# A change to a kernel

A Trainium2 kernel in raw Bass. Each change is traced through the code before it is run; then its result is given, and at the end why.

## The inputs

From the reference program:

~~~python
kernel_name = 'mk_decoder_preln_d1_seqx_r4_25f238'
~~~

The reference program's inputs, by name, type and shape:

~~~text
x: float32 [16, 128, 512]
ctx_2048: float32 [16, 128, 512]
mask_BxS2_bk0: bool [16, 128]
L0_attn_Wq: float32 [512, 512]
L0_attn_bq: float32 [512]
L0_attn_Wk: float32 [512, 512]
L0_attn_bk: float32 [512]
L0_attn_Wv: float32 [512, 512]
L0_attn_bv: float32 [512]
L0_attn_Wo: float32 [512, 512]
L0_attn_bo: float32 [512]
L0_attn_alibi_slopes: float32 [16]
L0_ffn_gate_w: float32 [512, 1536]
L0_ffn_up_w: float32 [512, 1536]
L0_ffn_down_w: float32 [1536, 512]
L0_ffn_gate_scale: float32 [1536]
L0_ffn_up_scale: float32 [1536]
L0_ffn_down_scale: float32 [512]
~~~

## The kernel

This version passes the check below. Parts that the changes do not touch are left out, as marked.

~~~python
from contextlib import ExitStack
import concourse.bass as bass
from concourse import mybir
B, S, D, H, F = 16, 128, 512, 16, 1536
HD = D // H
P = 128
KT = D // P
GT = 4
G = B // GT
TG = GT * S
HG = H // 4
FT = F // P
EPS = 1e-5
CAP = 30.0
X_SCALE = float(D) ** -0.5
NEG = 1e30
UNBOUNDED = 3e38
EXPONENT_BITS = 0x7F800000
MIN_NORMAL = 2.0 ** -6
ROUNDER = 1.5 * 2.0 ** 20
OVERFLOWS = 2.0 ** 128 / 464.0
ALU = mybir.AluOpType
ACT = mybir.ActivationFunctionType
AX = mybir.AxisListType
F32 = mybir.dt.float32
F32R = mybir.dt.float32r
U32 = mybir.dt.uint32
I32 = mybir.dt.int32
U8 = mybir.dt.uint8
Q_BANK, K_BANK, S_BANK, C_BANK, E_BANK = 0, 1, 2, 6, 7
T2_BANK, RO_BANK, XS_BANK, PT_BANK = 2, 3, 4, 5
F_BANK = 7
Q_BUFS = 6
SLABS = 3 * FT
GU_SLABS = 2 * FT
PLACES = (4, 5, 10, 11, 0, 1, 6, 7, 2, 3, 8, 9)
DOWN_FIRST = 8
ROUNDED = ((0, 2, 2, 2),) + ((4, 3, 0, 2),) * (G - 1)
FLAGGED = ((0, 0, 3, 2),) + ((3, 4, 0, 2),) * (G - 1)
PREPARED = ((0, 3, 2, 2),) + ((4, 3, 0, 2),) * (G - 1)
FIRST, REST, ALL = slice(0, P), slice(P, D), slice(0, D)
W_PARTS = ((0, FIRST), (1, FIRST), (0, REST), (1, REST), (2, ALL), (3, ALL))
V_PART, WO_PART = 4, 5
def slabs_at(table, g, hg):
    first = sum(map(sum, table[:g])) + sum(table[g][:hg])
    return range(first, first + table[g][hg])
def slabs_after(table):
    return range(sum(map(sum, table)), SLABS)
def build(nc, x, memT, mem, mask, wT, small, bv, bo, gate_w, up_w, down_w, down_s, out):
    quantized = nc.dram_tensor("quantized", [SLABS, P, 512], F32).ap()
    with ExitStack() as ctx:
        def sb(name, shape, dt, where=ctx):
            return where.enter_context(nc.sbuf_tensor(name, shape, dt))
        def sem(name):
            return ctx.enter_context(nc.semaphore(name))
        bank = [ctx.enter_context(nc.psum_tensor(f"bank{n}", [P, 512], F32)) for n in range(8)]
        x_res = sb("x_res", [P, B, D], F32)
        xn2 = sb("xn2", [P, GT, D], F32)
        identity = sb("identity", [P, P], F32)
        bn = [sb(f"bn{n}", [P, GT, 6], F32) for n in range(2)]
        mv = [sb(f"mv{n}", [P, GT, 2], F32) for n in range(2)]
        var_eps = [sb(f"var_eps{n}", [P, GT], F32) for n in range(2)]
        rstd = [sb(f"rstd{n}", [P, GT], F32) for n in range(2)]
        minus_half = sb("minus_half", [P, GT], F32)
        shift = sb("shift", [P, GT], F32)
        small_c = sb("small_c", [P, 3 * HG + 2 * FT], F32)
        bq_c, bk_c, slope_p = (small_c[:, n * HG:(n + 1) * HG] for n in range(3))
        gate_c, up_c = (small_c[:, 3 * HG + n * FT:3 * HG + (n + 1) * FT] for n in range(2))
        half_gate = sb("half_gate", [P, FT], F32)
        fuse_c = sb("fuse_c", [P, FT], F32)
        ones = sb("ones", [P, P], F32)
        sums_to = sb("sums_to", [P, GT, HD], F32)
        rec = sb("rec", [P, S], F32)
        flags = sb("flags", [P, GU_SLABS], F32)
        flag = sb("flag", [P, 1], F32)
        valid = sb("valid", [P, GT], F32)
        x_bias = sb("x_bias", [P, 2], F32)
        x_den = sb("x_den", [P, 2], F32)
        x_rec = sb("x_rec", [P, 2], F32)
        x_w = sb("x_w", [P, 2], F32)
        part_i = sb("part_i", [P, 1], I32)
        bits_i = sb("bits_i", [P, 2], I32)
        odd = sb("odd", [P, 2], F32)
        even = sb("even", [P, 2], F32)
        minus_odd = sb("minus_odd", [P, 1], F32)
        slope_lo = sb("slope_lo", [P, HG], F32)
        slope_part = sb("slope_part", [P, HG], F32)
        in_left = sb("in_left", [P, HG], F32)
        in_right = sb("in_right", [P, HG], F32)
        slope_hi = sb("slope_hi", [P, HG], F32R)
        place_n = sb("place_n", [P, S], F32)
        R_WO, R_XT, R_CT, R_END = 12288, 16384, 20480, 24576
        reduced = sb("reduced", [P, R_END], F32R)
        w_hi = reduced[:, 0:6144].rearrange("p (m k n) -> p m k n", m=3, k=KT)
        w_lo = reduced[:, 6144:12288].rearrange("p (m k n) -> p m k n", m=3, k=KT)
        wo_hi = reduced[:, R_WO:R_WO + 2048].rearrange("p (k n) -> p k n", k=KT)
        wo_lo = reduced[:, R_WO + 2048:R_XT].rearrange("p (k n) -> p k n", k=KT)
        xT_hi = reduced[:, R_XT:R_XT + 2048].rearrange("p (k n) -> p k n", k=KT)
        xT_lo = reduced[:, R_XT + 2048:R_CT].rearrange("p (k n) -> p k n", k=KT)
        cT_hi = reduced[:, R_CT:R_CT + 2048].rearrange("p (k n) -> p k n", k=KT)
        cT_lo = reduced[:, R_CT + 2048:R_END].rearrange("p (k n) -> p k n", k=KT)
        gu_w = reduced[:, 0:12288].rearrange("p (f w k n) -> p f w k n", f=FT, w=2, k=KT)
        down_q = reduced[:, R_WO:R_WO + 6144].rearrange("p (f n) -> p f n", f=FT)
        x3 = [(xT_hi, xT_lo)] + [(cT_hi, cT_lo)] * (G - 1)
        att = ExitStack()
        with att:
            xn1 = sb("xn1", [P, GT, D], F32, att)
            qT = sb("qT", [P, TG], F32, att)
            kT = sb("kT", [P, TG], F32, att)
            bias_l = sb("bias_l", [P, HG, S], F32R, att)
            bias_r = sb("bias_r", [P, HG, S], F32R, att)
            bv_b = sb("bv_b", [P, D], F32, att)
            bo_b = sb("bo_b", [P, D], F32, att)
            v = sb("v", [P, GT, D], F32, att)
            probs = sb("probs", [P, 4, GT, S], F32, att)
            ctxT = sb("ctxT", [P, TG], F32, att)
            q_w = sb("q_w", [P, Q_BUFS, 512], F32, att)
            q_m = sb("q_m", [P, 2, 512], F32, att)
            q_j = sb("q_j", [P, 2, 512], F32, att)
            x2T = sb("x2T", [P, KT, S], F32, att)
            memT_sb = sb("memT_sb", [P, GT, KT, S], F32, att)
            mem_sb = sb("mem_sb", [P, GT, D], F32, att)
            mask_u8 = sb("mask_u8", [P, B, S], U8, att)
            mask_cap = sb("mask_cap", [P, GT, S], F32, att)
            x_sc = sb("x_sc", [P, 2, S], F32, att)
            x_pT = sb("x_pT", [P, 2, S], F32, att)
        ffn = ExitStack()
        with ffn:
            tanh_g = sb("tanh_g", [P, 2, TG], F32, ffn)
            silu2 = sb("silu2", [P, 2, TG], F32, ffn)
            fused = sb("fused", [P, 2, TG], F32, ffn)
            f_parts = sb("f_parts", [P, FT, 2, TG], F32R, ffn)
            f_hi, f_lo = f_parts[:, :, 0], f_parts[:, :, 1]
            y_sb = sb("y_sb", [P, 2, D], F32, ffn)
            down_c = sb("down_c", [P, D], F32, ffn)
        raw = [x_res[:, GT * (m + 1):GT * (m + 2), :].rearrange("p i n -> p (i n)") for m in range(3)]
        raw += [memT_sb[:].rearrange("p i k s -> p (i k s)")]
        x_first_loaded = [sem(f"x_first_loaded{n}") for n in range(GT)]
        x_group_loaded = [sem(f"x_group_loaded{g}") for g in range(G)]
        raw_loaded = [sem(f"raw_loaded{n}") for n in range(len(W_PARTS))]
        small_loaded, params_loaded = sem("small_loaded"), sem("params_loaded")
        rstd_made, shift_made = sem("rstd_made"), sem("shift_made")
        consts_made, identity_made, sums_to_made = sem("consts_made"), sem("identity_made"), sem("sums_to_made")
        part_made, place_made, bits_made, bits_cast = sem("part_made"), sem("place_made"), sem("bits_made"), sem("bits_cast")
        slope_step, bias_made = sem("slope_step"), sem("bias_made")
        w_hi_made, w_lo_made = sem("w_hi_made"), sem("w_lo_made")
        fuse_c_made = sem("fuse_c_made")
        bn_done, var_ready, eps_added, rstd_ready, xn_ready = (
            [sem(f"{name}{n}") for n in range(2)]
            for name in ("bn_done", "var_ready", "eps_added", "rstd_ready", "xn_ready"))
        filled = [sem(f"filled{n}") for n in range(8)]
        drained = [sem(f"drained{n}") for n in range(8)]
        xT_hi_ready = sem("xT_hi_ready")
        exped, masked = sem("exped"), sem("masked")
        spread, ctx_hi, ctx_lo = sem("spread"), sem("ctx_hi"), sem("ctx_lo")
        bo_added = sem("bo_added")
        memT_loaded = [sem(f"memT_loaded{n}") for n in range(GT)]
        mem_loaded = [sem(f"mem_loaded{n}") for n in range(GT)]
        mask_step, mask_ready = sem("mask_step"), sem("mask_ready")
        xs_ready, xs_exped, xs_weight = sem("xs_ready"), sem("xs_exped"), sem("xs_weight")
        q_loaded = [sem(f"q_loaded{n}") for n in range(Q_BUFS)]
        q_stored = [sem(f"q_stored{n}") for n in range(Q_BUFS)]
        q_step, q_prepared, q_sum, q_rounded = sem("q_step"), sem("q_prepared"), sem("q_sum"), sem("q_rounded")
        q_over, q_flag, q_flagged, flag_summed = sem("q_over"), sem("q_flag"), sem("q_flagged"), sem("flag_summed")
        gu_loaded = [sem(f"gu_loaded{n}") for n in range(FT)]
        down_loaded, down_late_loaded, down_c_loaded = sem("down_loaded"), sem("down_late_loaded"), sem("down_c_loaded")
        x3_hi_ready, tanh_ready, f_hi_ready, f_lo_ready = (
            sem("x3_hi_ready"), sem("tanh_ready"), sem("f_hi_ready"), sem("f_lo_ready"))
        y_ready = sem("y_ready")
        y_stored = [sem(f"y_stored{n}") for n in range(2)]
        seat = {}
        seated = [0] * 8
        def wait_filled(e, item):
            b, n = seat[item]
            e.wait_ge(filled[b], n + 1)
            return bank[b]
        def wait_drained(e, item):
            b, n = seat[item]
            e.wait_ge(drained[b], n + 1)
        def drain_sem(item):
            return drained[seat[item][0]]
        def token_tile(g, i):
            return x_res[:, g * GT + i, :]
        def wait_rounded(e, n):
            if n < GU_SLABS:
                e.wait_ge(q_rounded, n + 1)
            else:
                e.wait_ge(q_flagged, n - GU_SLABS + 1)
        def stored(n):
            return q_stored[n % Q_BUFS], 16 * (n // Q_BUFS + 1)
        def lane_two(g):
            return G - 1 + g
        block = ctx.enter_context(nc.Block())
        @block.tensor
        def _(pe):
            def take(item, b):
                seat[item] = (b, seated[b])
                if seated[b]:
                    pe.wait_ge(drained[b], seated[b])
                seated[b] += 1
                return bank[b], filled[b]
            def transposes(dst, src):
                for k in range(KT):
                    ins = pe.transpose(dst[:, k * S:(k + 1) * S], src[:, k * P:(k + 1) * P], identity[:])
                return ins
            def products(dst, pairs):
                for n, (stationary, moving) in enumerate(pairs):
                    ins = pe.matmul(dst, stationary, moving, start=(n == 0), stop=(n == len(pairs) - 1))
                return ins
            def turn_x(g, i, b):
                dst, done = take(("N", g, i), b)
                pe.wait_ge(xn_ready[0], g * GT + i + 1)
                transposes(dst, xn1[:, i, :]).then_inc(done, 1)
            def v_proj(g, i, b):
                wait_drained(pe, ("N", g, i))
                if g == 0:
                    pe.wait_ge(w_lo_made, V_PART + 1)
                dst, done = take(("V", g, i), b)
                t = slice(i * S, (i + 1) * S)
                products(dst[:], [p for k in range(KT) for p in (
                    (xT_hi[:, k, t], w_hi[:, 2, k]), (xT_hi[:, k, t], w_lo[:, 2, k]),
                    (xT_lo[:, k, t], w_hi[:, 2, k]))]).then_inc(done, 1)
            def wo_proj(g, i, b):
                pe.wait_ge(ctx_lo, (g + 1) * HG)
                if g == 0:
                    pe.wait_ge(w_lo_made, WO_PART + 1)
                dst, done = take(("WO", g, i), b)
                t = slice(i * S, (i + 1) * S)
                products(dst[:], [p for k in range(KT) for p in (
                    (cT_hi[:, k, t], wo_hi[:, k]), (cT_hi[:, k, t], wo_lo[:, k]),
                    (cT_lo[:, k, t], wo_hi[:, k]))]).then_inc(done, 1)
# ... lines 232 to 297 left out
            def cross(g, k):
                if 0 <= k - 3 < GT:
                    i = k - 3
                    dst, done = take(("RO", g, i), RO_BANK)
                    wait_drained(pe, ("PT", g, i))
                    pe.wait_ge(mem_loaded[i], 16 * (g + 1))
                    pe.matmul(dst[:], x_pT[:, i % 2, :], mem_sb[:, i, :], start=True, stop=True).then_inc(done, 1)
                if 0 <= k - 2 < GT:
                    i = k - 2
                    dst, done = take(("PT", g, i), PT_BANK)
                    pe.wait_ge(xs_exped, g * GT + i + 1)
                    pe.transpose(dst[:, 0:S], x_sc[:, i % 2, :], identity[:]).then_inc(done, 1)
                if 0 <= k - 1 < GT:
                    i = k - 1
                    dst, done = take(("XS", g, i), XS_BANK)
                    wait_drained(pe, ("T2", g, i))
                    pe.wait_ge(memT_loaded[i], 16 * (g + 1))
                    products(dst[:, 0:S], [(x2T[:, k_, :], memT_sb[:, i, k_, :]) for k_ in range(KT)]).then_inc(done, 1)
                if k < GT:
                    dst, done = take(("T2", g, k), T2_BANK)
                    pe.wait_ge(xn_ready[1], g * GT + k + 1)
                    transposes(dst, xn2[:, k, :]).then_inc(done, 1)
            def gate_up(g, f, banks):
                if f == 0:
                    for i in range(GT):
                        wait_drained(pe, ("N", G, i) if g == 0 else ("T3", g, i))
                if g == 0:
                    pe.wait_ge(gu_loaded[f], 16)
                for w, name in ((0, "G"), (1, "U")):
                    dst, done = take((name, g, f), banks[w])
                    products(dst[:], [(gu_w[:, PLACES[f], w, k], part[:, k]) for k in range(KT) for part in x3[g]])\
                        .then_inc(done, 1)
            def turn_x3(g, i, b):
                dst, done = take(("T3", g, i), b)
                pe.wait_ge(xn_ready[1], lane_two(g) * GT + i + 1)
                transposes(dst, xn2[:, i, :]).then_inc(done, 1)
            def down(g, i, b):
                dst, done = take(("D", g, i), b)
                t = slice(i * S, (i + 1) * S)
                for f in range(FT):
                    if i == 0:
                        pe.wait_ge(f_lo_ready, g * FT + f + 1)
                    if g == 0 and i == 0 and f in (0, DOWN_FIRST):
                        pe.wait_ge(down_loaded if f == 0 else down_late_loaded, 16)
                    for n, part in enumerate((f_hi, f_lo)):
                        ins = pe.matmul(dst[:], part[:, f, t], down_q[:, f], start=(f + n == 0), stop=(f + n == FT))
                ins.then_inc(done, 1)
            def flag_sum():
                dst, done = take(("F",), F_BANK)
                pe.wait_ge(flag_summed, 1)
                pe.matmul(dst[:, 0:1], ones[:], flag[:], start=True, stop=True).then_inc(done, 1)
# ... lines 349 to 353 left out
            for g in range(G):
# ... lines 355 to 361 left out
                for i in range(GT):
                    v_proj(g, i, (C_BANK, E_BANK, Q_BANK, K_BANK)[i])
                    if g >= 2 and i != 2:
                        cross(g - 2, (4, 5, None, 6)[i])
                context(g, 0)
                scores(g, 1)
# ... lines 368 to 408 left out
            for g in range(G):
# ... lines 410 to 412 left out
                if g < G - 1:
                    for i in range(GT):
                        turn_x3(g + 1, i, (2, 4, 0, 1)[i] if g == 0 else i)
                for i in range(GT):
                    down(g, i, (5, 6, 7, 2)[i] if g == 0 else 4 + i)
                    if g == i == 0:
                        cross(G - 1, 6)
        @block.sync
        def _(sp):
            x_t = x.rearrange("b s d -> s b d")
            def weights(n):
                m, cols = W_PARTS[n]
                sp.dma_start(raw[m].rearrange("p (k n) -> p k n", k=KT)[:, :, cols],
                             wT[m].rearrange("(k p) n -> p k n", p=P)[:, :, cols]).then_inc(raw_loaded[n], 16)
# ... lines 427 to 438 left out
            def load_slab(n):
# ... lines 440 to 445 left out
                if n < GU_SLABS:
                    src = (gate_w, up_w)[n % 2].rearrange("(k p) (f m) -> f p k m", p=P, m=P)[n // 2]
                    sp.dma_start(dst.rearrange("p (k m) -> p k m", k=KT), src).then_inc(q_loaded[n % Q_BUFS], 16)
                else:
                    src = down_w.rearrange("(f p) n -> f p n", p=P)[n - GU_SLABS]
                    sp.dma_start(dst, src).then_inc(q_loaded[n % Q_BUFS], 16)
            def store_slab(n):
                wait_rounded(sp, n)
                sp.dma_start(quantized[n], q_w[:, n % Q_BUFS, :]).then_inc(q_stored[n % Q_BUFS], 16)
            def load_memT(g, i):
                if g:
                    wait_filled(sp, ("XS", g - 1, i))
                else:
                    sp.wait_ge(w_lo_made, WO_PART + 1)
                sp.dma_start(memT_sb[:, i], memT[g * GT + i].rearrange("(k p) m -> p k m", p=P)).then_inc(memT_loaded[i], 16)
            def load_mem(g, i):
                if g:
                    wait_filled(sp, ("RO", g - 1, i))
                sp.dma_start(mem_sb[:, i, :], mem[g * GT + i]).then_inc(mem_loaded[i], 16)
            def load_gate_up(f):
                for n in (2 * f, 2 * f + 1):
                    sp.wait_ge(*stored(n))
                sp.dma_start(gu_w[:, PLACES[f]].rearrange("p w k n -> p w (k n)").bitcast(F32),
                             quantized[2 * f:2 * f + 2].rearrange("w p n -> p w n")).then_inc(gu_loaded[f], 16)
            for m in range(G - 1):
                sp.wait_ge(w_lo_made, m + 3)
                sp.dma_start(x_res[:, GT * (m + 1):GT * (m + 2), :], x_t[:, GT * (m + 1):GT * (m + 2), :])\
                    .then_inc(x_group_loaded[m + 1], 16)
            for n in range(Q_BUFS):
                load_slab(n)
            def slab_steps(slabs):
                for n in slabs:
                    store_slab(n)
                    load_slab(n + Q_BUFS)
            for g in range(G):
                for hg in range(HG):
                    if hg == 1 and g:
                        for i in range(GT):
                            load_memT(g - 1, i)
                        for i in range(GT):
                            load_mem(g - 1, i)
                    if g == G - 1 and hg == 1:
                        wait_filled(sp, ("V", g, GT - 1))
                        for f in range(4):
                            load_gate_up(f)
                    if g == G - 1 and hg == 3:
                        wait_filled(sp, ("K", g, HG - 1))
                        for f in range(4, FT):
                            load_gate_up(f)
                    slab_steps(slabs_at(ROUNDED, g, hg))
            slab_steps(slabs_after(ROUNDED))
            for i in range(GT):
                load_memT(G - 1, i)
            for i in range(GT):
                load_mem(G - 1, i)
            for n in range(SLABS - Q_BUFS, SLABS):
                sp.wait_ge(*stored(n))
            wait_filled(sp, ("WO", G - 1, GT - 1))
            sp.dma_start(down_q[:, 0:DOWN_FIRST].bitcast(F32),
                         quantized[GU_SLABS:GU_SLABS + DOWN_FIRST].rearrange("f p n -> p f n")).then_inc(down_loaded, 16)
            wait_filled(sp, ("XS", G - 1, GT - 1))
            sp.dma_start(down_c[:], down_s.partition_broadcast(P)).then_inc(down_c_loaded, 16)
            wait_filled(sp, ("U", 0, FT - 1))
            sp.dma_start(down_q[:, DOWN_FIRST:].bitcast(F32),
                         quantized[GU_SLABS + DOWN_FIRST:].rearrange("f p n -> p f n")).then_inc(down_late_loaded, 16)
            for t in range(B):
                sp.wait_ge(y_ready, t + 1)
                sp.dma_start(out[t], y_sb[:, t % 2, :]).then_inc(y_stored[t % 2], 16)
            sp.wait_ge(y_stored[0], 16 * B // 2)
            sp.wait_ge(y_stored[1], 16 * B // 2)
        @block.gpsimd
        def _(pool):
            pool.memset(identity[:], 0.0).then_inc(consts_made, 1)
            pool.memset(ones[:], 1.0).then_inc(consts_made, 1)
            pool.memset(minus_half[:], -0.5).then_inc(consts_made, 1)
            pool.memset(sums_to[:], 0.0).then_inc(consts_made, 1)
            pool.iota(part_i[:], pattern=[[0, 1]], base=0, channel_multiplier=1).then_inc(part_made, 1)
            pool.iota(place_n[:], pattern=[[1, S]], base=0, channel_multiplier=0,
                      allow_small_or_imprecise_dtypes=True).then_inc(place_made, 1)
            pool.wait_ge(consts_made, 4)
            pool.affine_select(out=identity[:], in_=identity[:], compare_op=ALU.not_equal, fill=1.0,
                               base=0, pattern=[[-1, P]], channel_multiplier=1).then_inc(identity_made, 1)
            for i in range(GT):
                pool.memset(sums_to[:, i, i * HD // GT:(i + 1) * HD // GT], 1.0).then_inc(sums_to_made, 1)
            def norm_scale(lane, n):
                scaled = n + (1 if lane else GT)
                pool.wait_ge(var_ready[lane], n * GT + GT)
                pool.tensor_scalar(var_eps[lane][:], mv[lane][:, :, 1], EPS, 1.0, ALU.add, ALU.mult)\
                    .then_inc(eps_added[lane], 1)
                pool.wait_ge(eps_added[lane], scaled)
                pool.tensor_tensor(rstd[lane][:], var_eps[lane][:], minus_half[:], ALU.pow).then_inc(rstd_ready[lane], 1)
            def low_part(g, hg):
                m = g * HG + hg
                pool.wait_ge(ctx_hi, m + 1)
                pool.tensor_tensor(cT_lo[:, hg, :], ctxT[:], cT_hi[:, hg, :].bitcast(F32), ALU.subtract)\
                    .then_inc(ctx_lo, 1)
            def causal(g, hg):
                for j in range(4):
                    pool.wait_ge(exped, (g * HG + hg) * 4 + j + 1)
                    pool.affine_select(out=probs[:, j], in_=probs[:, j], compare_op=ALU.is_ge, fill=0.0,
                                       base=0, pattern=[[0, GT], [1, S]], channel_multiplier=-1).then_inc(masked, 1)
            def round_slabs(slabs):
                for n in slabs:
                    w, m = q_w[:, n % Q_BUFS, :], q_m[:, n % 2, :]
                    pool.wait_ge(q_prepared, n + 1)
                    pool.tensor_tensor(w, w, m, ALU.add).then_inc(q_sum, 1)
                    pool.wait_ge(q_sum, n + 1)
                    pool.tensor_tensor(w, w, m, ALU.subtract).then_inc(q_rounded, 1)
            def flag_slabs(slabs):
                for n in slabs:
                    if n >= GU_SLABS:
                        w = q_w[:, n % Q_BUFS, :]
                        pool.wait_ge(q_flag, n + 1)
                        pool.tensor_tensor(w, w, q_j[:, n % 2, :], ALU.add).then_inc(q_flagged, 1)
            def add_bo(g, i):
                pool.wait_ge(xn_ready[0], (g + 1) * GT)
                pool.tensor_tensor(token_tile(g, i), token_tile(g, i), bo_b[:], ALU.add).then_inc(bo_added, 1)
            pool.wait_ge(bits_cast, 1)
            pool.tensor_scalar(even[:], odd[:], -1.0, 1.0, ALU.mult, ALU.add).then_inc(slope_step, 1)
            pool.tensor_scalar(minus_odd[:], odd[:, 0:1], -1.0, 1.0, ALU.mult, ALU.mult).then_inc(slope_step, 1)
            for i in range(GT):
                pool.wait_ge(eps_added[0], i + 1)
                pool.tensor_tensor(rstd[0][:, i:i + 1], var_eps[0][:, i:i + 1], minus_half[:, i:i + 1], ALU.pow)\
                    .then_inc(rstd_made, 1)
            pool.wait_ge(small_loaded, 16)
            pool.tensor_scalar(slope_hi[:], slope_p[:], 1.0, 1.0, ALU.mult, ALU.mult).then_inc(slope_step, 1)
            pool.wait_ge(slope_step, 3)
            pool.tensor_tensor(slope_lo[:], slope_p[:], slope_hi[:].bitcast(F32), ALU.subtract).then_inc(slope_step, 1)
            pool.tensor_scalar(slope_part[:], slope_hi[:].bitcast(F32), even[:, 1:2], 1.0, ALU.mult, ALU.mult)\
                .then_inc(slope_step, 1)
            pool.wait_ge(slope_step, 5)
            pool.tensor_scalar(slope_lo[:], slope_lo[:], odd[:, 1:2], 1.0, ALU.mult, ALU.mult).then_inc(slope_step, 1)
            pool.wait_ge(slope_step, 6)
            pool.tensor_tensor(slope_part[:], slope_part[:], slope_lo[:], ALU.add).then_inc(slope_step, 1)
            pool.wait_ge(slope_step, 7)
            pool.tensor_scalar(in_left[:], slope_part[:], odd[:, 0:1], 1.0, ALU.mult, ALU.mult).then_inc(slope_step, 1)
            pool.tensor_scalar(in_right[:], slope_part[:], even[:, 0:1], 1.0, ALU.mult, ALU.mult).then_inc(slope_step, 1)
            pool.wait_ge(slope_step, 9)
            pool.wait_ge(place_made, 1)
            for hg in range(HG):
                pool.tensor_scalar(bias_l[:, hg, :], place_n[:], even[:, 0:1], in_left[:, hg:hg + 1], ALU.mult, ALU.add)\
                    .then_inc(bias_made, 1)
                pool.tensor_scalar(bias_r[:, hg, :], place_n[:], minus_odd[:], in_right[:, hg:hg + 1], ALU.mult, ALU.add)\
                    .then_inc(bias_made, 1)
            pool.wait_ge(params_loaded, 16 * 3)
            for g in range(G):
                slabs = slabs_at(ROUNDED, g, 0)
                if g == 0:
                    for i in range(GT):
                        add_bo(g, i)
                else:
                    round_slabs(slabs[:1])
                causal(g, 0)
                if g:
                    low_part(g - 1, 3)
                    norm_scale(0, g + 1)
                    for i in range(2):
                        add_bo(g, i)
                    round_slabs(slabs[1:])
                else:
                    round_slabs(slabs)
                flag_slabs(slabs_at(FLAGGED, g, 0))
                slabs = slabs_at(ROUNDED, g, 1)
                if g:
                    round_slabs(slabs[:1])
                else:
                    norm_scale(0, g + 1)
                causal(g, 1)
                if g == 0:
                    low_part(g, 0)
                    round_slabs(slabs)
                else:
                    for i in range(2, GT):
                        add_bo(g, i)
                    round_slabs(slabs[1:])
                flag_slabs(slabs_at(FLAGGED, g, 1))
                if g:
                    low_part(g, 0)
                if g:
                    norm_scale(1, g - 1)
                slabs = slabs_at(ROUNDED, g, 2)
                round_slabs(slabs[:1])
                causal(g, 2)
                low_part(g, 1)
                round_slabs(slabs[1:])
                flag_slabs(slabs_at(FLAGGED, g, 2))
                slabs = slabs_at(ROUNDED, g, 3)
                round_slabs(slabs[:1])
                causal(g, 3)
                low_part(g, 2)
                round_slabs(slabs[1:])
                flag_slabs(slabs_at(FLAGGED, g, 3))
            def ffn_low(g, f):
                pool.wait_ge(f_hi_ready, g * FT + f + 1)
                pool.tensor_tensor(f_lo[:, f, :], fused[:, f % 2, :], f_hi[:, f, :].bitcast(F32),
                                   ALU.subtract).then_inc(f_lo_ready, 1)
            late, flagged = slabs_after(ROUNDED), slabs_after(FLAGGED)
            ffn_low(0, 0)
            flag_slabs(flagged[:1])
            round_slabs(late[:1])
            ffn_low(0, 1)
            round_slabs(late[1:2])
            low_part(G - 1, 3)
            flag_slabs(flagged[1:2])
            ffn_low(0, 2)
            round_slabs(late[2:])
            flag_slabs(flagged[2:3])
            ffn_low(0, 3)
            flag_slabs(flagged[3:])
            norm_scale(1, G - 1)
            for f in range(4, FT):
                ffn_low(0, f)
                if f == 7:
                    norm_scale(1, lane_two(1))
            for g in range(1, G):
                for f in range(FT):
                    ffn_low(g, f)
                    if f == 6 and g < G - 1:
                        norm_scale(1, lane_two(g + 1))
        @block.scalar
        def _(act):
            def weight_high(n):
                m, cols = W_PARTS[n]
                act.wait_ge(raw_loaded[n], 16)
                dst = w_hi[:, m] if m < 3 else wo_hi
                act.activation(dst[:, :, cols], raw[m].rearrange("p (k n) -> p k n", k=KT)[:, :, cols],
                               ACT.Copy).then_inc(w_hi_made, 1)
            def x_high(g, i):
                src = wait_filled(act, ("N", g, i))
                act.activation(xT_hi[:, :, i * S:(i + 1) * S], src[:].rearrange("p (k s) -> p k s", k=KT),
                               ACT.Copy).then_inc(xT_hi_ready, 1)
            def k_out(g, hg):
                src = wait_filled(act, ("K", g, hg))
                act.activation(kT[:], src[:], ACT.Identity, bias=bk_c[:, hg:hg + 1]).then_inc(drain_sem(("K", g, hg)), 1)
            def q_out(g, hg):
                src = wait_filled(act, ("Q", g, hg))
                act.activation(qT[:], src[:], ACT.Identity, bias=bq_c[:, hg:hg + 1]).then_inc(drain_sem(("Q", g, hg)), 1)
            def tanh(g, hg, j):
                src = wait_filled(act, ("S", g, hg, j))
                act.activation(probs[:, j].rearrange("p i s -> p (i s)"), src[:], ACT.Tanh,
                               scale=1.0 / (float(HD) ** 0.5 * CAP)).then_inc(drain_sem(("S", g, hg, j)), 1)
            def exp(g, hg, j):
                wait_drained(act, ("S", g, hg, j))
                act.activation(probs[:, j], probs[:, j], ACT.Exp, scale=CAP).then_inc(exped, 1)
            def context_high(g, hg):
                if g and hg == 0:
                    wait_filled(act, ("WO", g - 1, GT - 1))
                wait_drained(act, ("C", g, hg))
                act.activation(cT_hi[:, hg, :], ctxT[:], ACT.Copy).then_inc(ctx_hi, 1)
            def flag_slabs(slabs):
                for n in slabs:
                    w, over = q_w[:, n % Q_BUFS, :], q_j[:, n % 2, :]
                    act.wait_ge(q_rounded, n + 1)
                    if n - 2 >= GU_SLABS:
                        act.wait_ge(q_flagged, n - 2 - GU_SLABS + 1)
                    act.activation(over, w, ACT.Copy, scale=OVERFLOWS).then_inc(q_over, 1)
                    act.wait_ge(q_over, n + 1)
                    act.activation(over, over, ACT.Copy, scale=0.0,
                                   accum_out=flags[:, n:n + 1] if n < GU_SLABS else None).then_inc(q_flag, 1)
            def cross(g, k):
                if 0 <= k - 2 < GT:
                    i = k - 2
                    src = wait_filled(act, ("PT", g, i))
                    act.activation(x_pT[:, i % 2, :], src[:, 0:S], ACT.Copy).then_inc(drain_sem(("PT", g, i)), 1)
                if 0 <= k - 1 < GT:
                    n = (k - 1) % 2
                    act.wait_ge(xs_ready, g * GT + k)
                    act.activation(x_sc[:, n, :], x_sc[:, n, :], ACT.Exp, bias=x_bias[:, n:n + 1],
                                   accum_out=x_den[:, n:n + 1]).then_inc(xs_exped, 1)
                if k < GT:
                    src = wait_filled(act, ("T2", g, k))
                    act.activation(x2T[:].rearrange("p k s -> p (k s)"), src[:], ACT.Copy)\
                        .then_inc(drain_sem(("T2", g, k)), 1)
            def norm_first(i):
                act.wait_ge(shift_made, i + 1)
                act.activation(xn1[:, i, :], token_tile(0, i), ACT.Identity, bias=shift[:, i:i + 1],
                               scale=rstd[0][:, i:i + 1]).then_inc(xn_ready[0], 1)
            norm_first(0)
            norm_first(1)
            x_high(0, 0)
            norm_first(2)
            x_high(0, 1)
            norm_first(3)
            weight_high(0)
            x_high(0, 2)
            x_high(0, 3)
            weight_high(1)
            weight_high(2)
            weight_high(3)
            act.wait_ge(small_loaded, 16)
            q_out(0, 0)
            k_out(0, 0)
            weight_high(V_PART)
            for g in range(G):
                flagged = slabs_at(FLAGGED, g, 0)
                for j in range(4):
                    tanh(g, 0, j)
                q_out(g, 1)
                if g >= 2:
                    cross(g - 2, 2)
                exp(g, 0, 0)
                exp(g, 0, 1)
                k_out(g, 1)
                if g >= 2:
                    cross(g - 2, 3)
                exp(g, 0, 2)
                exp(g, 0, 3)
                if g:
                    context_high(g - 1, 3)
                if g == 1:
                    weight_high(WO_PART)
                for k in range(4, 7):
                    flag_slabs(flagged[k - 4:k - 3])
                    if g >= 2:
                        cross(g - 2, k)
                for j in range(4):
                    tanh(g, 1, j)
                q_out(g, 2)
                for j in range(4):
                    exp(g, 1, j)
                k_out(g, 2)
                if g == 0:
                    context_high(g, 0)
                flag_slabs(slabs_at(FLAGGED, g, 1))
                if g:
                    context_high(g, 0)
                for j in range(4):
                    tanh(g, 2, j)
                context_high(g, 1)
                q_out(g, 3)
                for j in range(4):
                    exp(g, 2, j)
                k_out(g, 3)
                for i in range(GT):
                    x_high(g + 1, i)
                flag_slabs(slabs_at(FLAGGED, g, 2))
                if g < G - 1:
                    for j in range(4):
                        tanh(g, 3, j)
                    q_out(g + 1, 0)
                    exp(g, 3, 0)
                    exp(g, 3, 1)
                    if g:
                        cross(g - 1, 0)
                    exp(g, 3, 2)
                    exp(g, 3, 3)
                    k_out(g + 1, 0)
                    if g:
                        cross(g - 1, 1)
                    context_high(g, 2)
                    flag_slabs(slabs_at(FLAGGED, g, 3))
            def x3_high(g):
                for i in range(GT):
                    src = wait_filled(act, ("T3", g, i))
                    act.activation(cT_hi[:, :, i * S:(i + 1) * S], src[:].rearrange("p (k s) -> p k s", k=KT),
                                   ACT.Copy).then_inc(x3_hi_ready, 1)
            def gate(g, f):
                src = wait_filled(act, ("G", g, f))
                act.activation(tanh_g[:, f % 2, :], src[:], ACT.Tanh, scale=half_gate[:, f:f + 1]).then_inc(tanh_ready, 1)
            def high(g, f):
                wait_drained(act, ("U", g, f))
                if g == 0 and f == 1:
                    act.wait_ge(bo_added, B)
                if g == 0 and f == 2:
                    wait_filled(act, ("C", G - 1, HG - 1))
                if g == 0 and f == 6:
                    act.wait_ge(ctx_lo, G * HG)
                    for n in range(SLABS - Q_BUFS, SLABS):
                        act.wait_ge(*stored(n))
                if g == 0 and f == FT - 1:
                    wait_filled(act, ("XS", G - 1, GT - 1))
                act.activation(f_hi[:, f, :], fused[:, f % 2, :], ACT.Copy).then_inc(f_hi_ready, 1)
            late = slabs_after(FLAGGED)
            act.wait_ge(fuse_c_made, 3)
            for j in range(4):
                tanh(G - 1, 3, j)
            exp(G - 1, 3, 0)
            exp(G - 1, 3, 1)
            gate(0, 0)
            exp(G - 1, 3, 2)
            exp(G - 1, 3, 3)
            cross(G - 2, 0)
            context_high(G - 1, 2)
            high(0, 0)
            gate(0, 1)
            flag_slabs(slabs_at(FLAGGED, G - 1, 3))
            high(0, 1)
            cross(G - 2, 1)
            flag_slabs(late[:1])
            gate(0, 2)
            context_high(G - 1, 3)
            cross(G - 2, 2)
            high(0, 2)
            flag_slabs(late[1:2])
            gate(0, 3)
            cross(G - 2, 3)
            high(0, 3)
            flag_slabs(late[2:3])
            cross(G - 2, 4)
            cross(G - 2, 5)
            flag_slabs(late[3:])
            cross(G - 2, 6)
            gate(0, 4)
            high(0, 4)
            gate(0, 5)
            high(0, 5)
            for k in range(6):
                gate(0, 6 + k)
                cross(G - 1, k)
                high(0, 6 + k)
            x3_high(1)
            for g in range(1, G):
                for f in range(FT):
                    gate(g, f)
                    if f >= 1:
                        high(g, f - 1)
                high(g, FT - 1)
                if g < G - 1:
                    x3_high(g + 1)
        @block.vector
        def _(dve):
            def norm_stats(lane, n, i, tile):
                dve.bn_stats(bn[lane][:, i, :], tile).then_inc(bn_done[lane], 1)
            def norm_moments(lane, n):
                for i in range(GT):
                    dve.wait_ge(bn_done[lane], n * GT + i + 1)
                    dve.bn_aggr(mv[lane][:, i, :], bn[lane][:, i, :]).then_inc(var_ready[lane], 1)
            def norm_apply(lane, n, g):
                dst = (xn1, xn2)[lane]
                dve.wait_ge(rstd_ready[lane], n + lane)
                for i in range(GT):
                    dve.tensor_scalar(dst[:, i, :], token_tile(g, i), mv[lane][:, i, 0:1], rstd[lane][:, i:i + 1],
                                      ALU.subtract, ALU.mult).then_inc(xn_ready[lane], 1)
            def x_low(g, i):
                dve.wait_ge(xT_hi_ready, g * GT + i + 1)
                b, _ = seat["N", g, i]
                dve.tensor_tensor(xT_lo[:, :, i * S:(i + 1) * S], bank[b][:].rearrange("p (k s) -> p k s", k=KT),
                                  xT_hi[:, :, i * S:(i + 1) * S].bitcast(F32), ALU.subtract)\
                    .then_inc(drain_sem(("N", g, i)), 1)
            def v_out(g, i):
                src = wait_filled(dve, ("V", g, i))
                dve.tensor_tensor(v[:, i, :], src[:], bv_b[:], ALU.add).then_inc(drain_sem(("V", g, i)), 1)
            def wo_out(g, i):
                src = wait_filled(dve, ("WO", g, i))
                t = token_tile(g, i)
                dve.wait_ge(bo_added, g * GT + i + 1)
                dve.tensor_tensor(t, src[:], t, ALU.add).then_inc(drain_sem(("WO", g, i)), 1)
                wait_drained(dve, ("WO", g, i))
                norm_stats(1, g, i, t)
            def normalize_context(g, hg):
                m = g * HG + hg
                sums = wait_filled(dve, ("E", g, hg))
                dve.reciprocal(rec[:], sums[:, 0:S]).then_inc(drain_sem(("E", g, hg)), 1)
                wait_drained(dve, ("E", g, hg))
                if m:
                    dve.wait_ge(ctx_lo, m)
                for i in range(GT):
                    dve.stream_shuffle(ctxT[:, i * S:(i + 1) * S], rec[:], [i * HD // GT] * HD).then_inc(spread, 1)
                dve.wait_ge(spread, (m + 1) * GT)
                src = wait_filled(dve, ("C", g, hg))
                dve.tensor_tensor(ctxT[:], src[:], ctxT[:], ALU.mult).then_inc(drain_sem(("C", g, hg)), 1)
            def masks(g):
                dve.tensor_copy(mask_cap[:], mask_u8[:, g * GT:(g + 1) * GT, :]).then_inc(mask_step, 1)
                dve.wait_ge(mask_step, g + 1)
                dve.tensor_reduce(valid[:], mask_cap[:], AX.X, ALU.max).then_inc(mask_ready, 1)
                dve.wait_ge(mask_ready, 2 * g + 1)
                dve.tensor_scalar(mask_cap[:], mask_cap[:], UNBOUNDED, -NEG, ALU.mult, ALU.add).then_inc(mask_ready, 1)
            def cross(g, k):
                if 0 <= k - 3 < GT:
                    i = k - 3
                    n = i % 2
                    at = g * GT + i
                    dve.wait_ge(xs_exped, at + 1)
                    dve.reciprocal(x_rec[:, n:n + 1], x_den[:, n:n + 1]).then_inc(xs_weight, 1)
                    dve.wait_ge(xs_weight, 2 * at + 1)
                    dve.tensor_tensor(x_w[:, n:n + 1], x_rec[:, n:n + 1], valid[:, i:i + 1], ALU.mult).then_inc(xs_weight, 1)
                    dve.wait_ge(xs_weight, 2 * at + 2)
                    src = wait_filled(dve, ("RO", g, i))
                    t = token_tile(g, i)
                    dve.scalar_tensor_tensor(t, src[:], x_w[:, n:n + 1], t, ALU.mult, ALU.add)\
                        .then_inc(drain_sem(("RO", g, i)), 1)
                if 0 <= k - 1 < GT:
                    i = k - 1
                    n = i % 2
                    src = wait_filled(dve, ("XS", g, i))
                    dve.wait_ge(mask_ready, 2 * g + 2)
                    dve.scalar_tensor_tensor(x_sc[:, n, :], src[:, 0:S], X_SCALE, mask_cap[:, i, :], ALU.mult,
                                             ALU.min).then_inc(drain_sem(("XS", g, i)), 1)
                    wait_drained(dve, ("XS", g, i))
                    dve.tensor_reduce(x_bias[:, n:n + 1], x_sc[:, n, :], AX.X, ALU.max, negate=True)\
                        .then_inc(xs_ready, 1)
            def prepare_slabs(slabs):
                for n in slabs:
                    w, m = q_w[:, n % Q_BUFS, :], q_m[:, n % 2, :]
                    dve.wait_ge(q_loaded[n % Q_BUFS], 16 * (n // Q_BUFS + 1))
                    if n > 1:
                        dve.wait_ge(q_rounded, n - 1)
                    dve.tensor_scalar(m.bitcast(U32), w.bitcast(U32), EXPONENT_BITS, None, ALU.bitwise_and).then_inc(q_step, 1)
                    dve.wait_ge(q_step, n + 1)
                    dve.tensor_scalar(m, m, MIN_NORMAL, ROUNDER, ALU.max, ALU.mult).then_inc(q_prepared, 1)
            def weight_low(n):
                m, cols = W_PARTS[n]
                dve.wait_ge(w_hi_made, n + 1)
                hi, lo = (w_hi[:, m], w_lo[:, m]) if m < 3 else (wo_hi, wo_lo)
                dve.tensor_tensor(lo[:, :, cols], raw[m].rearrange("p (k n) -> p k n", k=KT)[:, :, cols],
                                  hi[:, :, cols].bitcast(F32), ALU.subtract).then_inc(w_lo_made, 1)
            dve.wait_ge(part_made, 1)
            dve.tensor_scalar(bits_i[:, 0:1], part_i[:], 1, None, ALU.bitwise_and).then_inc(bits_made, 1)
            dve.tensor_scalar(bits_i[:, 1:2], part_i[:], 2, 1, ALU.bitwise_and, ALU.logical_shift_right).then_inc(bits_made, 1)
            dve.wait_ge(bits_made, 2)
            dve.tensor_copy(odd[:], bits_i[:]).then_inc(bits_cast, 1)
            def first_shift(i):
                dve.wait_ge(rstd_made, i + 1)
                dve.tensor_scalar(shift[:, i:i + 1], mv[0][:, i, 0:1], rstd[0][:, i:i + 1], -1.0, ALU.mult, ALU.mult)\
                    .then_inc(shift_made, 1)
            for i in range(GT):
# ... lines 962 to 965 left out
                dve.wait_ge(var_ready[0], i + 1)
                dve.tensor_scalar(var_eps[0][:, i:i + 1], mv[0][:, i, 1:2], EPS, None, ALU.add).then_inc(eps_added[0], 1)
                if i:
                    first_shift(i - 1)
# ... lines 970 to 977 left out
            dve.wait_ge(small_loaded, 16)
            dve.tensor_scalar(half_gate[:], gate_c[:], 0.5, None, ALU.mult).then_inc(fuse_c_made, 1)
            dve.tensor_tensor(fuse_c[:], gate_c[:], up_c[:], ALU.mult).then_inc(fuse_c_made, 1)
            dve.wait_ge(fuse_c_made, 2)
            dve.tensor_scalar(fuse_c[:], fuse_c[:], 0.5, None, ALU.mult).then_inc(fuse_c_made, 1)
            dve.wait_ge(params_loaded, 16 * 3)
            def next_stats(g):
                if g < G:
                    dve.wait_ge(x_group_loaded[g], 16)
                for i in range(GT):
                    norm_stats(0, g, i, token_tile(g % G, i))
                norm_moments(0, g)
            for g in range(G):
                if g:
                    normalize_context(g - 1, 3)
                slabs = slabs_at(PREPARED, g, 0)
                if g >= 2:
                    cross(g - 2, 2)
# ... lines 996 to 1006 left out
                    cross(g - 2, 6)
                else:
                    for i in range(GT):
                        v_out(g, i)
# ... lines 1011 to 1013 left out
                if g:
                    masks(g - 1)
                else:
                    next_stats(1)
                normalize_context(g, 0)
                slabs = slabs_at(PREPARED, g, 1)
                norm_apply(0, g + 1, (g + 1) % G)
                prepare_slabs(slabs[:1] if g else slabs)
                if g:
                    wo_out(g - 1, 0)
# ... lines 1024 to 1033 left out
                if g:
                    norm_apply(1, g - 1, g - 1)
                prepare_slabs(slabs_at(PREPARED, g, 2))
                for i in range(GT):
                    x_low(g + 1, i)
# ... lines 1039 to 1043 left out
                normalize_context(g, 2)
                slabs = slabs_at(PREPARED, g, 3)
                prepare_slabs(slabs[:1])
                if g < G - 1:
# ... lines 1048 to 1051 left out
            def x3_low(g):
                for i in range(GT):
                    b, _ = seat["T3", g, i]
                    dve.wait_ge(x3_hi_ready, (g - 1) * GT + i + 1)
                    dve.tensor_tensor(cT_lo[:, :, i * S:(i + 1) * S], bank[b][:].rearrange("p (k s) -> p k s", k=KT),
                                      cT_hi[:, :, i * S:(i + 1) * S].bitcast(F32), ALU.subtract)\
                        .then_inc(drain_sem(("T3", g, i)), 1)
            def fuse(g, f):
                at = g * FT + f
                gates, _ = seat["G", g, f]
                dve.wait_ge(tanh_ready, at + 1)
                dve.scalar_tensor_tensor(silu2[:, f % 2, :], tanh_g[:, f % 2, :], 1.0, bank[gates][:], ALU.add, ALU.mult)\
                    .then_inc(drain_sem(("G", g, f)), 1)
                wait_drained(dve, ("G", g, f))
                ups = wait_filled(dve, ("U", g, f))
                if at >= 2:
                    dve.wait_ge(f_lo_ready, at - 1)
                dve.scalar_tensor_tensor(fused[:, f % 2, :], ups[:], fuse_c[:, f:f + 1], silu2[:, f % 2, :],
                                         ALU.mult, ALU.mult).then_inc(drain_sem(("U", g, f)), 1)
            def y_out(g):
                for i in range(GT):
                    src = wait_filled(dve, ("D", g, i))
                    t = g * GT + i
                    if t == 0:
                        dve.wait_ge(down_c_loaded, 16)
                    if t >= 2:
                        dve.wait_ge(y_stored[t % 2], 16 * (t // 2))
                    dve.tensor_tensor(y_sb[:, t % 2, :], src[:], down_c[:], ALU.mult).then_inc(drain_sem(("D", g, i)), 1)
                    wait_drained(dve, ("D", g, i))
                    dve.tensor_tensor(y_sb[:, t % 2, :], y_sb[:, t % 2, :], token_tile(g, i), ALU.add).then_inc(y_ready, 1)
            late = slabs_after(PREPARED)
            fuse(0, 0)
            prepare_slabs(late[:1])
# ... lines 1085 to 1127 left out
def kernel(**inputs):
# ... lines 1129 to 1132 left out
    def per_partition(vector):
        return np.ascontiguousarray(vector.reshape(-1, P).T)
# ... lines 1135 to 1150 left out
    args = [nc.dram_tensor(k, v.shape, mybir.dt.from_np(v.dtype), kind="ExternalInput").ap()
            for k, v in arrays.items()]
    out = nc.dram_tensor("out", (B, S, D), F32, kind="ExternalOutput").ap()
# ... lines 1154 to 1157 left out
~~~

## The check

Each version is built for the chip and then run in the instruction-level simulator with its race detector on. The run must end, and the outputs must be finite and agree with the reference within bounds. A version can fail by a data race, a semaphore race, a deadlock, NaN or inf, wrong values, a read of memory that it has not written, or a refusal by the build. The simulator fills memory that was never written with NaN and refuses most reads of bytes that still belong to an earlier tile.

## Change 1, to the kernel above

~~~diff
--- before.py
+++ after.py
@@ -35,9 +35,9 @@
 GU_SLABS = 2 * FT
 PLACES = (4, 5, 10, 11, 0, 1, 6, 7, 2, 3, 8, 9)
 DOWN_FIRST = 8
-ROUNDED = ((0, 2, 2, 2),) + ((4, 3, 0, 2),) * (G - 1)
-FLAGGED = ((0, 0, 3, 2),) + ((3, 4, 0, 2),) * (G - 1)
-PREPARED = ((0, 3, 2, 2),) + ((4, 3, 0, 2),) * (G - 1)
+ROUNDED = ((0, 1, 1, 2), (4, 4, 0, 2)) + ((4, 3, 0, 2),) * (G - 2)
+FLAGGED = ((0, 1, 1, 1), (4, 4, 0, 2)) + ((3, 4, 0, 2),) * (G - 2)
+PREPARED = ((0, 2, 1, 2), (4, 4, 0, 2)) + ((4, 3, 0, 2),) * (G - 2)
 FIRST, REST, ALL = slice(0, P), slice(P, D), slice(0, D)
 W_PARTS = ((0, FIRST), (1, FIRST), (0, REST), (1, REST), (2, ALL), (3, ALL))
 V_PART, WO_PART = 4, 5
@@ -624,16 +624,16 @@
                 if g:
                     norm_scale(1, g - 1)
                 slabs = slabs_at(ROUNDED, g, 2)
-                round_slabs(slabs[:1])
+                round_slabs(slabs[:1] if g else slabs[:0])
                 causal(g, 2)
                 low_part(g, 1)
-                round_slabs(slabs[1:])
+                round_slabs(slabs[1:] if g else slabs)
                 flag_slabs(slabs_at(FLAGGED, g, 2))
                 slabs = slabs_at(ROUNDED, g, 3)
-                round_slabs(slabs[:1])
+                round_slabs(slabs[:1] if g else slabs[:0])
                 causal(g, 3)
                 low_part(g, 2)
-                round_slabs(slabs[1:])
+                round_slabs(slabs[1:] if g else slabs)
                 flag_slabs(slabs_at(FLAGGED, g, 3))
             def ffn_low(g, f):
                 pool.wait_ge(f_hi_ready, g * FT + f + 1)
~~~

### Trace

1. The diff, hunk by hunk.
 - `ROUNDED`: g=0 goes from (0,2,2,2) to (0,1,1,2) and g=1 from (4,3,0,2) to (4,4,0,2). It drives Pool `round_slabs` and SP `slab_steps`.
 - `FLAGGED`: g=0 goes from (0,0,3,2) to (0,1,1,1) and g=1 from (3,4,0,2) to (4,4,0,2). It drives ACT and Pool `flag_slabs`, `q_j`, `flags`, `q_over`, `q_flag` and `q_flagged`.
 - `PREPARED`: g=0 goes from (0,3,2,2) to (0,2,1,2) and g=1 to (4,4,0,2). It drives DVE `prepare_slabs`, `q_m`, `q_step` and `q_prepared`.
 - Pool hunk: at g=0, hg=2 and hg=3, all rounding now follows `causal` and `low_part`. Other groups keep one slab first.

2. Totals, with SLABS = 36.
 - `ROUNDED` cumulative: 0,1,2,4 | 8,12,12,14 | 18,21,21,23 | 27,30,30,32, which leaves 32..35 late.
 - `FLAGGED` cumulative: 0,1,2,3 | 7,11,11,13 | 16,20,20,22 | 25,29,29,31, which leaves 31..35 late.
 - `PREPARED` cumulative: 0,2,3,5 | 9,13,13,15 | 19,22,22,24 | 28,31,31,33, which leaves 33..35 late.
 - Prepared ≥ rounded ≥ flagged at every point, so the tables are consistent with each other.

3. g=0, hg=1. DVE prepares slabs 0 and 1 after `normalize_context(0,0)` and `norm_apply(0,1,1)`. The `n > 1` guard keeps both free of `q_rounded`. Pool runs `norm_scale(0,1)`, `causal(0,1)`, `low_part(0,0)`, then rounds slab 0. ACT now flags slab 0 after `context_high(0,0)` and waits for `q_rounded >= 1`. Could ACT be blocking something Pool needs? Pool needs `exped` up to 8 and `ctx_hi >= 1`; both come from ACT instructions before the flag. This wait is met.

4. g=0, hg=2. DVE prepares slab 2 under `dve.wait_ge(q_rounded, 1)`, which slab 0 meets. Pool runs `causal(0,2)` and `low_part(0,1)`, then rounds slab 1, prepared one phase earlier. ACT flags slab 1 after `context_high(0,1)` and the `exp(0,2,j)` calls, so `q_rounded >= 2` arrives.

5. g=0, hg=3. DVE prepares slab 3 when `q_rounded >= 2`. Slab 4 needs `q_rounded >= 3`, meaning slab 2 rounded, and that rounding now sits behind `causal(0,3)` and `low_part(0,2)`. Does this close a cycle? `low_part(0,2)` needs `ctx_hi >= 3`. ACT gives it after the four `exp(0,3,j)` and `k_out(1,0)`, and `normalize_context(0,2)` stands before the DVE preparation. The `x_low(1,i)` calls that the Q and K projections need also stand earlier on DVE. The printed lines show no cycle. The rest of DVE's hg=3 branch, and `scores`, `context` and `qk_proj`, are left out, so no more is claimed there. ACT flags slab 2 once Pool has rounded it.

6. Semaphore values on ACT after g=0: slabs 0, 1 and 2 were flagged, one increment each, so `q_over` = 3 and `q_flag` = 3.

7. g=1, hg=0, the consumers of the count that is now 4.
 - SP uses `slab_steps(slabs_at(ROUNDED, g, hg))`, which takes any length.
 - Pool uses `slabs[:1]` then `slabs[1:]`, i.e. slab 4, then 5, 6, 7: complete.
 - Pool's own `flag_slabs(slabs_at(FLAGGED, 1, 0))` covers 3..6 and acts only for `n >= GU_SLABS`, so it does nothing.
 - ACT differs: `flagged = slabs_at(FLAGGED, g, 0)` is range(3,7), and it is consumed by `for k in range(4, 7): flag_slabs(flagged[k - 4:k - 3])`.
 - By hand: k=4 takes [0:1] = slab 3; k=5 takes [1:2] = slab 4; k=6 takes [2:3] = slab 5. The loop ends there, and [3:4] = slab 6 is never taken.

8. Is slab 6 picked up elsewhere on ACT? The next use is `flag_slabs(slabs_at(FLAGGED, g, 1))`. `slabs_at` computes first = 3 + 4 = 7, so this is range(7,11). hg=2 is empty, hg=3 is 11 and 12, and the late range starts at 31. No printed ACT call contains slab 6. The old g=1 row had 3 at hg=0, exactly what the three slices consume, so the old constant lost nothing.

9. The effect on counts. After slabs 3, 4 and 5, `q_over` = 6. In g=1, hg=1, ACT reaches n=7: `act.activation(over, w, ACT.Copy, scale=OVERFLOWS).then_inc(q_over, 1)` brings it to 7, and then `act.wait_ge(q_over, n + 1)` asks for 8. Only this line increments `q_over`, and every later increment is behind the wait on the same queue. The Trainium skill's page "ScalarE" does not say otherwise, and its PSUM page states that ScalarE's queue is strict FIFO. ACT therefore cannot move past it.

10. Could another engine supply the missing increment? Pool increments `q_sum`, `q_rounded` and `q_flagged`; DVE increments `q_step` and `q_prepared`; SP increments `q_loaded` and `q_stored`. None touches `q_over` in the printed code. `load_slab`'s waits are left out. If one of them counts flags for slab 6, that load would also stall, which has the same character.

11. Who then stalls? ACT never issues `context_high(1,0)`, which follows that flag call at g=1. Pool's `low_part(1,0)` waits for `ctx_hi >= 5` for ever, and PE starves for scores drained by `tanh(1,2,j)`. SP's final waits on `y_ready` never complete.

12. Remaining places. Late Pool: [:1], [1:2] and [2:] cover 32..35, and the flags [:1], [1:2], [2:3] and [3:] cover 31..35. Late ACT slices the same way and ends with `late[3:]`. g=2 and g=3 keep 3 at hg=0, which matches the loop. DVE's handling of four slabs at g=1, hg=1 after `slabs[:1]`, and of three late slabs, is in lines left out. `flags` column 6 would also stay unwritten, but the stall comes before any use of it.

13. Weighing. The g=0 reordering closes on the waits in steps 3 to 5. The certain fault is the skipped slab 6, which leaves `q_over` one short on every schedule, so ACT is expected to block for ever at slab 7. No earlier race or unwritten read appears on the printed path. The forecast is a deadlock.

Verdict before the run: it deadlocks (chance of passing: 3 in 100).

### Result

The version deadlocked.

~~~text
DeadlockException: Deadlock detected!
simulate(): machine quiescent with 32 timeline(s) still parked — deadlock:
  core 0 I-3975: parked on SemWait { wait: SyncWait { sync_type: semaphore, id: 192, ant_name: Some("q_over"), wait_mode: sem_ge_imm, wait_value: Some(8), wait_reg: None }, receive_overhead_ns: 0 }
  core 0 I-4421: parked on SemWait { wait: SyncWait { sync_type: semaphore, id: 160, ant_name: Some("ctx_hi"), wait_mode: sem_ge_imm, wait_value: Some(5), wait_reg: None }, receive_overhead_ns: 35 }
  core 0 I-4990: parked on SemWait { wait: SyncWait { sync_type: semaphore, id: 192, ant_name: Some("q_over"), wait_mode: sem_ge_imm, wait_value: Some(8), wait_reg: None }, receive_overhead_ns: 8 }
[cut]
~~~

## Trying a fix

Steps 7 to 9 found it: ACT's three slices at g=1, hg=0 skip slab 6, so `q_over` reaches 7 while slab 7 waits for 8 (I-4990). I-4421 is `low_part(1,0)` at `ctx_hi` 5; I-3975 is likely `load_slab(13)`. The list is cut.

~~~diff
--- before.py
+++ after.py
@@ -756,5 +756,5 @@
                     weight_high(WO_PART)
                 for k in range(4, 7):
-                    flag_slabs(flagged[k - 4:k - 3])
+                    flag_slabs(flagged[k - 4:k - 3] if k < 6 else flagged[2:])
                     if g >= 2:
                         cross(g - 2, k)
~~~

At k=6 ACT now takes slabs 5 and 6, so `q_over` is 7 before slab 7 and its increment gives 8. Rows of three or fewer are unchanged. Slab 6 is rounded in the same phase on Pool, which waits for nothing later on ACT. The main risk is left-out DVE code: `PREPARED` now has four slabs at g=1, hg=1 and three late ones, and fixed slices there could drop one. A pass is likelier than not. Chance of passing: 73 in 100.

The patched version passed the check.

The run confirms that flagging slab 6 at k=6 removes the deadlock; the patched version was not run on a chip. The patch cures the fault, adds only the waits and increments of slab 6's own flagging, and gives up no part of the change. The left-out vector-engine lines feared in the forecast did not fail here. Linking I-3975 to `load_slab(13)` was a guess at left-out lines, which the pass does not settle.

## Why change 1 failed

The deciding rule comes from the code: a counter awaited as `n + 1` needs every earlier slab to pass the line that increments it. Before the change, the rows of `FLAGGED` for g=1 to 3 held 3 at hg=0, which is what the three one-slab slices consume, and g=0 held none. A chip would hang too, because no other printed line increments `q_over`; not run there.

The trace in hindsight. The forecast was right, and steps 7 to 9 decided it. Steps 5, 10 and 12 touch left-out lines, in `load_slab`, `scores`, `context` and parts of the vector engine's schedule, and say so; the verdict does not depend on them. Step 10's remark that a load counting the flags of slab 6 would also stall holds for a wait on `q_flag`, but not for one on `q_over`: that wait asks for 7, and slab 7's own increment supplies it. The `q_over` waits in the printed messages ask for 8. The patched version keeps the new tables and the later rounding at g=0, so the doubts about a cycle there and about the vector engine's handling of four slabs are settled for the simulator. Column 6 of `flags`, noted in step 12 as unwritten, is written in the patched version, because slab 6 is then flagged.

To carry over. When a schedule table's counts change, run every consumer's slices by hand against the new length, above all a fixed loop of one-item slices, and check that each item increments the counter that later items await by index.
